# A change to a kernel

A Trainium2 kernel in raw Bass. Each change is traced through the code before it is run; then its result is given, and at the end why.

## The inputs

From the reference program:

~~~python
kernel_name = 'mk_adaln_ffn_d1_seqx_r4_291817'
_drawn_inputs = setup_inputs
def setup_inputs(seed: int=0):
    np.random.seed(seed)
    _w = jnp.asarray
    def _rec_inputs():
        import jax
        import jax.numpy as jnp
        _rk = jax.random.key(seed)
        x = 7.22e-05 + 1 * jax.random.normal(jax.random.fold_in(_rk, 1), (2, 1024, 256), jnp.float32)
        _lenS = 1024 - jax.random.randint(jax.random.fold_in(_rk, 7), (2,), 0, max(1, 1024 // 4) + 1, jnp.int32)
        _lenS2 = 1024 - jax.random.randint(jax.random.fold_in(_rk, 8), (2,), 0, max(1, 1024 // 4) + 1, jnp.int32)
        cond_8 = jax.random.uniform(jax.random.fold_in(_rk, 11), (2, 8), jnp.float32, 0.0, 0.999837)
        return (x, cond_8)
    x, cond_8 = _rec_inputs()
    def _L0_cond_setup():
        import jax, jax.numpy as jnp
        import numpy as np
        key = jax.random.key(seed)
        k1, k2, k3, k4, k5 = jax.random.split(key, 5)
        B, N, T, O, G = (32, 64, 256, 256, 8)
        x = jax.random.normal(k1, (B, N, T), dtype=jnp.float32)
        y = jax.random.uniform(k2, (B, G), dtype=jnp.float32)
        weight = jax.random.normal(k3, (G, O, T), dtype=jnp.float32) * (1.0 / np.sqrt(T))
        mask = jax.random.uniform(k4, (O, T), dtype=jnp.float32)
        bias = jax.random.normal(k5, (O,), dtype=jnp.float32)
        return {'x': x, 'y': y, 'weight': weight, 'mask': mask, 'bias': bias}
    _L0_cond_all = _L0_cond_setup()
    _L0_cond_in = {k: v for k, v in _L0_cond_all.items() if k in ('weight', 'mask', 'bias')}
    del _L0_cond_all
    def _L0_ffn_setup():
        import jax, jax.numpy as jnp
        import numpy as np
        B, S, D, H, E = (4, 512, 256, 1024, 8)
        key = jax.random.key(seed)
        ks = jax.random.split(key, 8)
        s_d = 1.0 / np.sqrt(D)
        s_h = 1.0 / np.sqrt(H)
        return {'x': jax.random.normal(ks[0], (B, S, D), dtype=jnp.float32), 'gate_w': jax.random.uniform(ks[1], (E, D), jnp.float32, -s_d, s_d), 'gate_b': jax.random.uniform(ks[2], (E,), jnp.float32, -s_d, s_d), 'w1': jax.random.uniform(ks[3], (E, H, D), jnp.float32, -s_d, s_d), 'b1': jax.random.uniform(ks[4], (E, H), jnp.float32, -s_d, s_d), 'w2': jax.random.uniform(ks[5], (E, D, H), jnp.float32, -s_h, s_h), 'b2': jax.random.uniform(ks[6], (E, D), jnp.float32, -s_h, s_h)}
    _L0_ffn_all = _L0_ffn_setup()
    _L0_ffn_in = {k: v for k, v in _L0_ffn_all.items() if k in ('gate_w', 'gate_b', 'w1', 'b1', 'w2', 'b2')}
    del _L0_ffn_all
    return {'x': x, 'cond_8': cond_8, 'L0_cond_weight': _L0_cond_in['weight'], 'L0_cond_mask': _L0_cond_in['mask'], 'L0_cond_bias': _L0_cond_in['bias'], 'L0_ffn_gate_w': _L0_ffn_in['gate_w'], 'L0_ffn_gate_b': _L0_ffn_in['gate_b'], 'L0_ffn_w1': _L0_ffn_in['w1'], 'L0_ffn_b1': _L0_ffn_in['b1'], 'L0_ffn_w2': _L0_ffn_in['w2'], 'L0_ffn_b2': _L0_ffn_in['b2']}
def setup_inputs(seed=0):
    import zlib
    import numpy as np
    out = dict(_drawn_inputs(seed))
    spreads = {}
    factors = {'L0_ffn_b1': 4.216, 'L0_ffn_b2': 3.278}
    for name, (base, spread) in spreads.items():
        noise = np.random.default_rng([zlib.crc32(name.encode()), seed]).standard_normal(out[name].shape)
        drawn = base * np.exp(spread * noise) if base else spread * noise
        out[name] = jnp.asarray(drawn.astype(out[name].dtype))
    for name, factor in factors.items():
        out[name] = (out[name] * factor).astype(out[name].dtype)
    return out
~~~

## The kernel

This version passes the check below. Parts that the changes do not touch are left out, as marked.

~~~python
from contextlib import ExitStack
import concourse.bass as bass
from concourse import mybir
ALU = mybir.AluOpType
ACT = mybir.ActivationFunctionType
AX = mybir.AxisListType
F32 = mybir.dt.float32
F16 = mybir.dt.float16
BF16 = mybir.dt.bfloat16
I32 = mybir.dt.int32
P = 128
B, S, D = 2, 1024, 256
E, H, G = 8, 1024, 8
TOK = B * S
TT = TOK // P
TPB = S // P
KD = D // P
# ... lines 18 to 31 stand in the diff
RING = 4
HALF = KH * P // 2
LOOPS = (SLOT_TILES - 3) // RING
assert SLOT_TILES == 3 + RING * LOOPS
def build(nc, x_t, x_rows, cond_y, cond_w, cond_mask, cond_bias, gate_t, gate_b, w_all, b1_t, b2, out):
    xf_rows = nc.dram_tensor("xf_rows", [TOK, D], F32, kind="Internal").ap()
    with ExitStack() as ctx:
        def sb(name, shape, dt=F32):
            return ctx.enter_context(nc.sbuf_tensor(name, shape, dt))
        def sem(name):
            return ctx.enter_context(nc.semaphore(name))
        wsp = sb("wsp", [P, (CHUNKS + AHEAD) * 2 * CH], F16)
        def place32(n):
            return wsp[:, bass.ds(n * 2 * CH, 2 * CH)].bitcast(F32)
        def hi_of(n):
            return wsp[:, bass.ds(n * 2 * CH, CH)]
        def lo_of(n):
            return wsp[:, bass.ds(n * 2 * CH + CH, CH)]
        at = (CHUNKS + AHEAD - 2 * CPE) * 2 * CH
# ... lines 51 to 64 stand in the diff
        hT = sb("hT", [P, 2, 2, KH * P], F16)
        products = hT[:, :, :, :].rearrange("p b a n -> p (b a n)").bitcast(F32).rearrange("p (r n) -> p r n", n=CW)
        b2_all = sb("b2_all", [P, E, D])
        y_all = sb("y_all", [P, B * G])
# ... lines 69 to 75 stand in the diff
        ident = sb("ident", [P, P])
        ones = sb("ones", [P, P])
        before = sb("before", [P, P], BF16)
        ones_h = sb("ones_h", [P, P], BF16)
# ... lines 80 to 87 stand in the diff
        pick = sb("pick", [P, TT, E])
        first = sb("first", [P, TT])
        oh = sb("oh", [P, E, TT], BF16)
        count = sb("count", [P, E])
        per_tile = sb("per_tile", [P, E * TT])
        upto = sb("upto", [P, E, TT])
        padded_i = sb("padded_i", [P, 2, E], I32)
        padded = sb("padded", [P, E])
        ends = sb("ends", [P, E])
        offs = sb("offs", [P, 3, E])
        place = sb("place", [P, E, TT])
        slot_f = sb("slot_f", [P, TT])
        slot_i = sb("slot_i", [P, 3, TT], I32)
        slot_lo = sb("slot_lo", [P, TT])
        slot_hi = sb("slot_hi", [P, TT])
        sel = sb("sel", [P, TT, ST])
        tok_rhs = sb("tok_rhs", [P, TT, 2 * ST], BF16)
# ... lines 105 to 123 stand in the diff
        ld_cw = [sem(f"ld_cw{n}") for n in range(4)]
        ld_x = [sem(f"ld_x{n}") for n in range(B)]
        ld_chunk = [sem(f"ld_chunk{n}") for n in range(CPE)]
        landed = sem("landed")
        consts = sem("consts")
# ... lines 129 to 134 stand in the diff
        wT_ready = sem("wT_ready")
# ... lines 136 to 142 stand in the diff
        hi_ready = sem("hi_ready")
        lo_pool = sem("lo_pool")
        lo_dve = sem("lo_dve")
        lo_late = sem("lo_late")
        oh_ready = sem("oh_ready")
        rank_ps = sem("rank_ps")
        dve_step = sem("dve_step")
        tok_rhs_ready = sem("tok_rhs_ready")
        tok_ps = sem("tok_ps")
        experts_known = sem("experts_known")
        routed = sem("routed")
        x_in = [sem(f"x_in{n}") for n in range(RING)]
        res_in = [sem(f"res_in{n}") for n in range(RING)]
        stored = [sem(f"stored{n}") for n in range(RING)]
        res_ready = sem("res_ready")
        xT_ps = sem("xT_ps")
        xhi_ready = sem("xhi_ready")
        xlo_ready = sem("xlo_ready")
        w1_ready = sem("w1_ready")
        w2_ready = sem("w2_ready")
        h_ps = sem("h_ps")
        h_sum = sem("h_sum")
        hhi_ready = sem("hhi_ready")
        hlo_ready = sem("hlo_ready")
# ... lines 167 to 194 stand in the diff
            sp.dma_start(y_all[:, :], cond_y.partition_broadcast(P)).then_inc(ld_y, 16)
            for n in range(4):
# ... lines 197 to 203 stand in the diff
                sp.dma_start(place32(e * CPE + q + AHEAD), src).then_inc(ld_chunk[q], 16)
# ... lines 205 to 227 stand in the diff
            g.memset(ident[:, :], 0.0).then_inc(pool_step, 1)
            g.memset(ones_h[:, :], 1.0).then_inc(pool_step, 1)
            pool.wait_ge(pool_step, 2)
            g.affine_select(out=ident[:, :], in_=ident[:, :], compare_op=ALU.not_equal, fill=1.0, base=0,
# ... lines 232 to 244 stand in the diff
                g.iota(t, pattern, base=base, channel_multiplier=cm,
                       allow_small_or_imprecise_dtypes=True).then_inc(consts, 1)
# ... lines 247 to 272 stand in the diff
                if i >= RING:
                    pool.wait_ge(xT_ps, i - RING + 1)
                g.indirect_dma_start(xg[:, i % RING, :], None, xf_rows, token(i),
                                     bounds_check=TOK - 1, oob_is_err=False).then_inc(x_in[i % RING], 16)
            def gather_res(i):
                if i >= RING:
                    pool.wait_ge(stored[i % RING], 16 * (i // RING))
                g.indirect_dma_start(res[:, i % RING, :], None, x_rows, token(i),
                                     bounds_check=TOK - 1, oob_is_err=False).then_inc(res_in[i % RING], 16)
            def add_b2(i):
                e = pool.value_load(tile_expert[0:1, i:i + 1], min_val=0, max_val=E - 1)
                pool.wait_ge(res_in[i % RING], 16 * (i // RING + 1))
                g.tensor_tensor(res[:, i % RING, :], res[:, i % RING, :],
                                b2_all[:, bass.ds(e, 1), :].rearrange("p a n -> p (a n)"), ALU.add).then_inc(res_ready, 1)
            def scatter(i):
                pool.wait_ge(y_ready, i + 1)
                g.indirect_dma_start(out, token(i), res[:, i % RING, :], None,
                                     bounds_check=TOK - 1, oob_is_err=False).then_inc(stored[i % RING], 16)
            pool.wait_ge(pool_step, 4)
            pool.wait_ge(rows_stored, 64)
# ... lines 293 to 297 left out
            pool.wait_ge(experts_known, 1)
            for i in range(SLOT_TILES):
                if i + RING < SLOT_TILES:
                    gather_x(i + RING)
                if i + 1 < SLOT_TILES:
# ... lines 303 to 306 left out
            scatter(SLOT_TILES - 2)
            scatter(SLOT_TILES - 1)
            for n in range(RING):
                pool.wait_ge(stored[n], 16 * ((SLOT_TILES - n + RING - 1) // RING))
        @block.scalar
        def _(act):
            a = nc.scalar
# ... lines 314 to 381 stand in the diff
            v = nc.vector
            step = [0]
            def then(ins):
# ... lines 385 to 390 stand in the diff
                if n % 2 == 0:
                    dve.wait_ge(ld_cw[n // 2], 16)
                if n == 0:
                    then(v.tensor_scalar(acc, condw[:, 0, :], y_all[:, 0:1], None, ALU.mult))
                else:
# ... lines 396 to 433 stand in the diff
                            ALU.is_equal).then_inc(oh_ready, 1)
            dve.wait_ge(rank_ps, 1)
            then(v.tensor_copy(per_tile[:, :], ps_count))
            v.tensor_reduce(count[:, :], per_tile[:, :].rearrange("p (e t) -> p e t", e=E), AX.X, ALU.add)
            upto_f = upto[:, :, :].rearrange("p e t -> p (e t)")
            then(v.tensor_tensor_scan(upto_f, ones[:, 0:E * TT], per_tile[:, :], 0.0, ALU.mult, ALU.add))
            then(v.tensor_scalar(padded_i[:, 0, :], count[:, :], float(P - 1), None, ALU.add))
            then(v.tensor_scalar(padded_i[:, 1, :], padded_i[:, 0, :], -P, None, ALU.bitwise_and))
            then(v.tensor_copy(padded[:, :], padded_i[:, 1, :]))
            v.tensor_tensor(offs[:, 1, :], upto[:, :, TT - 1], count[:, :], ALU.subtract)
            then(v.tensor_tensor_scan(ends[:, :], ones[:, 0:E], padded[:, :], 0.0, ALU.mult, ALU.add))
            then(v.tensor_tensor(offs[:, 0, :], ends[:, :], padded[:, :], ALU.subtract))
            then(v.tensor_tensor(offs[:, 2, :], offs[:, 0, :], offs[:, 1, :], ALU.subtract))
            place_f = place[:, :, :].rearrange("p e t -> p (e t)")
            then(v.tensor_tensor(place_f, upto_f, per_tile[:, :], ALU.subtract))
            then(v.tensor_tensor(place_f, ps_prefix, place_f, ALU.add))
            then(v.tensor_tensor(place[:, :, :], place[:, :, :], offs[:, 2, :].unsqueeze(2).to_broadcast([P, E, TT]), ALU.add))
            then(v.tensor_tensor(place[:, :, :], place[:, :, :], oh[:, :, :], ALU.mult))
            then(v.tensor_reduce(slot_f[:, :], place[:, :, :].rearrange("p e t -> p t e"), AX.X, ALU.add))
            then(v.tensor_copy(slot_i[:, 0, :], slot_f[:, :]))
            v.tensor_scalar(slot_i[:, 1, :], slot_i[:, 0, :], P - 1, None, ALU.bitwise_and)
            then(v.tensor_scalar(slot_i[:, 2, :], slot_i[:, 0, :], 7, None, ALU.logical_shift_right))
            v.tensor_copy(slot_lo[:, :], slot_i[:, 1, :])
            then(v.tensor_copy(slot_hi[:, :], slot_i[:, 2, :]))
            then(v.tensor_tensor(sel[:, :, :], tile_no[:, :].unsqueeze(1).to_broadcast([P, TT, ST]),
                                 slot_hi[:, :].unsqueeze(2).to_broadcast([P, TT, ST]), ALU.is_equal))
            v.tensor_scalar(tok_rhs[:, :, 0:ST], sel[:, :, :], part_no[:, 0:1], None, ALU.mult)
            v.tensor_tensor(tok_rhs[:, :, ST:2 * ST], sel[:, :, :],
# ... lines 462 to 498 stand in the diff
                    h = ps_h[b][q].rearrange("p (k n) -> p k n", k=4)
                    v.tensor_tensor(h, h, bias, ALU.add).then_inc(h_sum, 1)
            def h_lo(i, b):
                for q in range(2):
                    dve.wait_ge(hhi_ready, 2 * i + q + 1)
                    v.scalar_tensor_tensor(hT[:, b, 1, q * HALF:(q + 1) * HALF], ps_h[b][q], 0.0,
                                           hT[:, b, 0, q * HALF:(q + 1) * HALF], ALU.max, ALU.subtract).then_inc(hlo_ready, 1)
            def y_out(i, b, r):
                dve.wait_ge(y_ps, i + 1)
# ... lines 508 to 528 stand in the diff
        @block.tensor
        def _(pe):
            t_ = nc.tensor
            def turn_w(b):
                pe.wait_ge([wbot0_ready, wbot1_ready][b], 1)
                for kt in range(KD):
                    for ko in range(KD):
                        last = t_.transpose(ps_wT[b][:, kt * D + ko * P:kt * D + ko * P + P],
                                            wbot[:, b, ko, kt * P:kt * P + P], ident[:, :])
                last.then_inc(wT_ps, 1)
            def fold_gate(b):
                for kt in range(KD):
# ... lines 541 to 576 stand in the diff
            last.then_inc(tok_ps, 1)
            pe.wait_ge(routed, 1)
            pe.wait_ge(experts_known, 1)
            def turn_x(i, b, r, turn):
                pe.wait_ge(x_in[r], 16 * turn)
                if late(i, 1):
                    pe.wait_ge(xlo_ready, i)
                for k in range(KD):
                    last = t_.transpose(ps_xT[:, k * P:(k + 1) * P], xg[:, r, k * P:(k + 1) * P], ident[:, :])
                last.then_inc(xT_ps, 1)
            def layer1(i, b):
                pe.wait_ge(w1_ready, i + 1)
                pe.wait_ge(xlo_ready, i + 1)
                if late(i, 2):
                    pe.wait_ge(hlo_ready, 2 * i - 2)
                for c in range(KH):
                    o = ps_h[b][c // 4][:, (c % 4) * P:(c % 4 + 1) * P]
                    for k in range(KD):
                        for wp, xp in ((0, 0), (0, 1), (1, 0)):
                            w = k * 2 * CH + wp * CH + c * P
                            last = t_.matmul(o, w1s[:, b, w:w + P], xs[:, b, xp, k * P:(k + 1) * P],
                                             start=(k + wp + xp == 0), stop=(k == KD - 1 and wp == 1))
                    if c % 4 == 3:
                        last.then_inc(h_ps, 1)
            def layer2(i, b):
                e = pe.value_load(tile_expert[0:1, bass.ds(i, 1)], min_val=0, max_val=E - 1)
                pe.wait_ge(w2_ready, i + 1)
                pe.wait_ge(hlo_ready, 2 * i + 2)
                if late(i, 2):
                    pe.wait_ge(y_ready, i - 1)
                for c in range(KH):
                    chunk = CPL + c * D // CH
                    low = wsp[:, bass.ds(e * (CPE * 2 * CH) + chunk * 2 * CH + CH + c * D % CH, D)]
                    high = w2s[:, b, c * D:(c + 1) * D]
                    for hp, w in ((0, high), (1, high), (0, low)):
                        last = t_.matmul(ps_y[b], hT[:, b, hp, c * P:(c + 1) * P], w,
# ... lines 613 to 625 stand in the diff
    import numpy as np
    import concourse.bacc as bacc
    from concourse.bass_utils import run_bass_kernel_spmd
    def c(a):
# ... lines 630 to 633 left out
    rows = x.reshape(TOK, D)
    w1_l = w1.transpose(0, 2, 1).reshape(E, KD, P, H).transpose(0, 2, 1, 3).reshape(E, P, D * H // P)
    w2_l = w2.transpose(0, 2, 1).reshape(E, KH, P, D).transpose(0, 2, 1, 3).reshape(E, P, D * H // P)
    arrays = {
        "x_t": c(rows.T.reshape(KD, P, TOK).transpose(1, 0, 2)),
        "x_rows": c(rows),
        "cond_y": c(y.reshape(B * G)),
        "cond_w": c(cw.reshape(4, 2, KD, P, D).transpose(0, 3, 1, 2, 4).reshape(4, P, 2, CW)),
        "cond_mask": c(cm.reshape(KD, P, D).transpose(1, 0, 2).reshape(P, CW)),
# ... lines 643 to 655 left out
~~~

## The check

Each version is built for the chip and then run in the instruction-level simulator with its race detector on. The run must end, and the outputs must be finite and agree with the reference within bounds. A version can fail by a data race, a semaphore race, a deadlock, NaN or inf, wrong values, a read of memory that it has not written, or a refusal by the build. The simulator fills memory that was never written with NaN and refuses most reads of bytes that still belong to an earlier tile.

## Change 1, to the kernel above

~~~diff
--- before.py
+++ after.py
@@ -18,14 +18,14 @@
 KH = H // P
 SLOT_TILES = TOK // P + E - 1
 ST = SLOT_TILES + 1
-RW = D + E
+NT = SLOT_TILES + 3
 CW = KD * D
 CH = 1024
 CPL = D * H // P // CH
 CPE = 2 * CPL
 CHUNKS = E * CPE
 AHEAD = 2
-POOL_FROM, POOL_TO = CPE, 2 * CPE
+POOL_SPLITS = CPE
 EARLY = 2 * CPE
 PER_TILE = 2
 WSCALE = 64.0
@@ -51,14 +51,14 @@
         condw = wsp[:, at:at + CPE * 2 * CH].bitcast(F32).rearrange("p (g n) -> p g n", g=G)
         at += CPE * 2 * CH
         xT = wsp[:, at:at + CPE * 2 * CH].bitcast(F32).rearrange("p (k n) -> p k n", k=KD)
-        stage = sb("stage", [P, TT * RW + 2 * CW + 2 * KD * RW + CW])
-        xfl = stage[:, 0:TT * RW].rearrange("p (t n) -> p t n", n=RW)
-        at = TT * RW
+        stage = sb("stage", [P, TT * D + 5 * CW])
+        xf = stage[:, 0:TT * D].rearrange("p (t n) -> p t n", n=D)
+        at = TT * D
         wbot = stage[:, at:at + 2 * CW].rearrange("p (b k n) -> p b k n", b=B, k=KD)
         oh_slot = stage[:, at:at + TT * P // 2].bitcast(BF16).rearrange("p (t n) -> p t n", t=TT)
         at += 2 * CW
-        rhs = stage[:, at:at + 2 * KD * RW].rearrange("p (b k n) -> p b k n", b=B, k=KD)
-        at += 2 * KD * RW
+        w_t = stage[:, at:at + 2 * CW].rearrange("p (b n) -> p b n", b=B)
+        at += 2 * CW
         mask = stage[:, at:at + CW]
         w1s = stage[:, 0:2 * CPL * CH].bitcast(F16).rearrange("p (b n) -> p b n", b=2)
         w2s = stage[:, 2 * CPL * CH:3 * CPL * CH].bitcast(F16).rearrange("p (b n) -> p b n", b=2)
@@ -69,7 +69,9 @@
         gate = sb("gate", [P, KD, E])
         bias_col = sb("bias_col", [P, KD])
         bias_mat = sb("bias_mat", [P, KD, P])
-        row_bias = sb("row_bias", [P, RW])
+        gate_w = sb("gate_w", [P, B, KD * E])
+        logit_bias = sb("logit_bias", [P, E])
+        logits = sb("logits", [P, TT, E])
         gate_bias = sb("gate_bias", [P, E])
         b1_raw = sb("b1_raw", [P, E, KH])
         b1_s = sb("b1_s", [P, E, KH])
@@ -80,8 +82,8 @@
         iota_r = sb("iota_r", [P, P], BF16)
         e_less_8 = sb("e_less_8", [P, E])
         tile_no = sb("tile_no", [P, ST])
-        tile_at = sb("tile_at", [P, ST])
-        usual_goal = sb("usual_goal", [P, ST])
+        tile_at = sb("tile_at", [P, NT])
+        usual_goal = sb("usual_goal", [P, NT])
         tok_tile = sb("tok_tile", [P, TT])
         part_no = sb("part_no", [P, 1])
         best = sb("best", [P, TT])
@@ -105,19 +107,23 @@
         tok_f = sb("tok_f", [P, 2 * ST])
         tok_sum = sb("tok_sum", [P, ST])
         tok_of_slot = sb("tok_of_slot", [P, ST], I32)
-        past = sb("past", [P, ST, E])
-        tile_e = sb("tile_e", [P, 3, ST])
+        past = sb("past", [P, NT, E])
+        tile_e = sb("tile_e", [P, NT])
+        goal_f = sb("goal_f", [P, 2, NT])
+        packed = sb("packed", [P, 2, ST])
         tile_expert = sb("tile_expert", [P, ST], I32)
-        split_goal = sb("split_goal", [P, ST], I32)
+        tile_plan = sb("tile_plan", [P, ST], I32)
         xg = sb("xg", [P, RING, D])
         res = sb("res", [P, RING, D])
         xs = sb("xs", [P, 2, 2, D], F16)
         psum = ctx.enter_context(nc.psum_tensor("psum", [P, 8, 512], F32))
         ps_prefix, ps_xT = psum[:, 0, 0:E * TT], psum[:, 0, 0:D]
         ps_wT = [psum[:, 1, :], psum[:, 2, :]]
-        ps_gate = [psum[:, 3, 0:(KD + 1) * E], psum[:, 0, 0:KD * E]]
+        ps_gate = [psum[:, 0, 0:KD * E], psum[:, 0, KD * E:2 * KD * E]]
+        ps_gate_bias = psum[:, 0, 2 * KD * E:(2 * KD + 1) * E]
+        ps_logits = psum[:, 3, 0:TT * E]
         ps_count, ps_tok = psum[:, 1, 0:E * TT], psum[:, 2, 0:2 * ST]
-        ps_rows = [psum[:, 4 + n, 0:RW] for n in range(4)]
+        ps_rows = [psum[:, 4 + n, 0:D] for n in range(4)]
         ps_h = [[psum[:, 1 + 2 * n + q, :] for q in range(2)] for n in range(2)]
         ps_y = [psum[:, 5 + n, 0:D] for n in range(2)]
         ld_y, ld_mask, ld_small, ld_b1, ld_b2 = map(sem, ["ld_y", "ld_mask", "ld_small", "ld_b1", "ld_b2"])
@@ -129,6 +135,7 @@
         pool_step = sem("pool_step")
         product_ready = sem("product_ready")
         cond_sum = sem("cond_sum")
+        raw_scaled = sem("raw_scaled")
         wbot0_ready = sem("wbot0_ready")
         wbot1_ready = sem("wbot1_ready")
         wT_ps = sem("wT_ps")
@@ -136,7 +143,8 @@
         bias_mat_ready = sem("bias_mat_ready")
         b1_ready = sem("b1_ready")
         gate_ps = sem("gate_ps")
-        rhs_ready = sem("rhs_ready")
+        gate_w_ready = sem("gate_w_ready")
+        logits_ps = sem("logits_ps")
         rows_ps = sem("rows_ps")
         rows_ready = sem("rows_ready")
         rows_stored = sem("rows_stored")
@@ -167,28 +175,34 @@
         y_ps = sem("y_ps")
         y_ready = sem("y_ready")
         N_CONST = 10
+        RANKS_AFTER = 2
+        HIGH_AFTER = (1, 3, 6, 10)
         def late(i, n):
             return not isinstance(i, int) or i >= n
-        def split_until(eng, a, split):
-            goal = eng.value_load(split_goal[0:1, bass.ds(a, 1)], min_val=0, max_val=CHUNKS - EARLY)
-            done = 0
-            if late(a, 1):
-                done = eng.value_load(split_goal[0:1, bass.ds(a - 1, 1)], min_val=0, max_val=CHUNKS - EARLY)
-            more = goal - done
-            with eng.If(more > 0):
-                with eng.Fori(0, more) as m:
-                    split(nc.s_assert_within(done + m, 0, CHUNKS - EARLY - 1, skip_runtime_bounds_check_because=
-                                             "done + m < goal, which is at most CHUNKS - EARLY"))
-            with eng.Else():
-                eng.nop()
-        def slot_tiles(eng, tile):
-            tile(0, 0, 0, 1)
-            tile(1, 1, 1, 1)
+        class Plan:
+            def __init__(self, eng, i):
+                word = eng.value_load(tile_plan[0:1, bass.ds(i + 1, 1)], min_val=0, max_val=(1 << 16) - 1)
+                self.expert, self.next_expert = word & 7, (word >> 3) & 7
+                self.goal, self.next_goal = (word >> 6) & 31, word >> 11
+            def split(self, eng, split, start=None):
+                done = self.goal if start is None else start
+                goal = self.next_goal if start is None else self.goal
+                more = goal - done
+                with eng.If(more > 0):
+                    with eng.Fori(0, more) as m:
+                        split(nc.s_assert_within(done + m, 0, CHUNKS - EARLY - 1, skip_runtime_bounds_check_because=
+                                                 "done + m < goal, which is at most CHUNKS - EARLY"))
+                with eng.Else():
+                    eng.nop()
+        def slot_tiles(eng, tile, plans=True):
+            plan = tile(0, 0, 0, 1, plans and Plan(eng, 0))
+            tile(1, 1, 1, 1, plan)
             with eng.Fori(0, LOOPS) as j:
+                plan = plans and Plan(eng, RING * j + 2)
                 for u in range(RING):
-                    tile(RING * j + 2 + u, u % 2, (2 + u) % RING, j + 1 + (2 + u) // RING)
+                    plan = tile(RING * j + 2 + u, u % 2, (2 + u) % RING, j + 1 + (2 + u) // RING, plan)
             i = SLOT_TILES - 1
-            tile(i, i % 2, i % RING, i // RING + 1)
+            tile(i, i % 2, i % RING, i // RING + 1, plans and Plan(eng, i))
         block = ctx.enter_context(nc.Block())
         @block.sync
         def _(sp):
@@ -197,7 +211,7 @@
                 sp.dma_start(condw[:, 2 * n:2 * n + 2, :], cond_w[n]).then_inc(ld_cw[n], 16)
                 if n == 0:
                     sp.dma_start(mask, cond_mask).then_inc(ld_mask, 16)
-            def load_x(b):
+            for b in range(B):
                 sp.dma_start(xT[:, :, b * S:(b + 1) * S], x_t[:, :, b * S:(b + 1) * S]).then_inc(ld_x[b], 16)
             def load_chunk(e, q):
                 src = w_all[bass.ds(e, 1), :, q * CH:(q + 1) * CH].rearrange("o p n -> (o p) n")
@@ -205,23 +219,39 @@
             def confirm(q, turn):
                 sp.wait_ge(ld_chunk[q], 16 * turn)
                 sp.sem_inc(landed, 1)
-            load_x(0)
-            for q in range(CPE):
-                load_chunk(0, q)
-            load_x(1)
             def load_expert(e):
-                for q in range(CPE):
-                    confirm(q, e)
-                    load_chunk(e, q)
-            with sp.Fori(1, E - 2) as e:
-                load_expert(e)
+                confirm(2, e)
+                load_chunk(e, 0)
+                confirm(3, e)
+                load_chunk(e, 1)
+                confirm(0, e + 1)
+                load_chunk(e, 2)
+                confirm(1, e + 1)
+                load_chunk(e, 3)
+            def store_rows(n):
+                sp.wait_ge(rows_ready, 4 * n + 4)
+                sp.dma_start(xf_rows[4 * n * P:(4 * n + 4) * P, :].rearrange("(t p) d -> p t d", p=P),
+                             xf[:, 4 * n:4 * n + 4, :]).then_inc(rows_stored, 16)
+            load_chunk(0, 0)
+            load_chunk(0, 1)
+            confirm(0, 1)
+            load_chunk(0, 2)
+            confirm(1, 1)
+            load_chunk(0, 3)
+            load_expert(1)
+            store_rows(0)
+            load_expert(2)
+            for n in range(1, TT // 4):
+                store_rows(n)
+            sp.wait_ge(x_in[1], 16)
             sp.wait_ge(wbot0_ready, 1)
             sp.wait_ge(wbot1_ready, 1)
-            load_expert(E - 2)
             sp.wait_ge(rows_ps, TT)
-            load_expert(E - 1)
-            for q in range(CPE):
-                confirm(q, E)
+            sp.wait_ge(rows_stored, 16 * TT // 4)
+            with sp.Fori(3, E) as e:
+                load_expert(e)
+            confirm(2, E)
+            confirm(3, E)
         @block.gpsimd
         def _(pool):
             g = nc.gpsimd
@@ -232,13 +262,10 @@
                             pattern=[[-1, P]], channel_multiplier=1).then_inc(consts, 1)
             g.memset(ones[:, :], 1.0).then_inc(consts, 1)
             acc = wbot[:, 1, :, :].rearrange("p k n -> p (k n)")
-            step = 2
-            for n in range(1, G):
+            for n in range(1, 4):
                 pool.wait_ge(product_ready, n + 1)
-                g.tensor_tensor(acc, products[:, 0, :] if n == 1 else acc, products[:, n % 4, :], ALU.add).then_inc(cond_sum, 1)
+                g.tensor_tensor(acc, products[:, 0, :] if n == 1 else acc, products[:, n, :], ALU.add).then_inc(cond_sum, 1)
                 pool.wait_ge(cond_sum, n)
-            pool.wait_ge(ld_mask, 16)
-            g.tensor_tensor(acc, acc, mask, ALU.mult).then_inc(wbot1_ready, 1)
             g.affine_select(out=before[:, :], in_=ones_h[:, :], compare_op=ALU.is_gt, fill=0.0, base=0,
                             pattern=[[1, P]], channel_multiplier=-1).then_inc(consts, 1)
             def iota(t, pattern, base=0, cm=0):
@@ -247,26 +274,18 @@
             iota(iota_r[:, :], [[1, P]])
             iota(e_less_8[:, :], [[1, E]], base=-E)
             iota(tile_no[:, :], [[1, ST]])
-            iota(tile_at[:, :], [[P, ST]])
+            iota(tile_at[:, :], [[P, NT]], base=-P)
             iota(tok_tile[:, :], [[1, TT]], base=-TT)
             iota(part_no[:, :], [[0, 1]], cm=1)
-            iota(usual_goal[:, :], [[PER_TILE, ST]])
+            iota(usual_goal[:, :], [[PER_TILE, NT]], base=-PER_TILE)
             g.memset(xg[:, :, :], 0.0).then_inc(pool_step, 1)
             g.memset(res[:, :, :], 0.0).then_inc(pool_step, 1)
-            def store_rows(n):
-                pool.wait_ge(rows_ready, 4 * n + 4)
-                pool.dma_start(xf_rows[4 * n * P:(4 * n + 4) * P, :].rearrange("(t p) d -> p t d", p=P),
-                               xfl[:, 4 * n:4 * n + 4, 0:D]).then_inc(rows_stored, 16)
-            for n in range(3):
-                store_rows(n)
-            for m, n in enumerate(range(POOL_FROM, POOL_TO)):
+            for n in range(POOL_SPLITS):
                 pool.wait_ge(hi_ready, n + 1)
                 raw = place32(n + AHEAD)
-                g.tensor_scalar(raw, raw, WSCALE, 1.0, ALU.mult, ALU.mult).then_inc(cond_sum, 1)
-                pool.wait_ge(cond_sum, G + m)
-                g.tensor_tensor(lo_of(n), raw, hi_of(n), ALU.subtract).then_inc(lo_pool if n < EARLY - AHEAD else lo_late, 1)
-                if m == 0:
-                    store_rows(3)
+                g.tensor_scalar(raw, raw, WSCALE, 1.0, ALU.mult, ALU.mult).then_inc(raw_scaled, 1)
+                pool.wait_ge(raw_scaled, n + 1)
+                g.tensor_tensor(lo_of(n), raw, hi_of(n), ALU.subtract).then_inc(lo_pool, 1)
             def token(i):
                 return bass.IndirectOffsetOnAxis(ap=tok_of_slot[:, i:i + 1], axis=0)
             def gather_x(i):
@@ -314,68 +333,73 @@
             act.dma_start(gate[:, :, :], gate_t).then_inc(ld_small, 16)
             act.dma_start(bias_col[:, :], cond_bias.rearrange("(k p) -> p k", p=P),
                           allow_slow_non_contiguous=True).then_inc(ld_small, 16)
-            act.dma_start(row_bias[:, 0:D], cond_bias.partition_broadcast(P)).then_inc(ld_small, 16)
             act.dma_start(gate_bias[:, :], gate_b.partition_broadcast(P)).then_inc(ld_small, 16)
             act.dma_start(b1_raw[:, :, :], b1_t).then_inc(ld_b1, 16)
             act.dma_start(b2_all[:, :, :], b2.partition_broadcast(P)).then_inc(ld_b2, 16)
             act.wait_ge(ld_y, 16)
-            for n in range(G):
+            for n in range(4):
                 if n % 2 == 0:
                     act.wait_ge(ld_cw[n // 2], 16)
-                if n >= 4:
-                    act.wait_ge(cond_sum, max(n - 4, 1))
-                a.mul(products[:, n % 4, :], condw[:, n, :], y_all[:, G + n:G + n + 1]).then_inc(product_ready, 1)
-            act.wait_ge(wT_ps, 1)
-            a.copy(rhs[:, 0, :, 0:D], ps_wT[0].rearrange("p (k n) -> p k n", k=KD)).then_inc(wT_ready, 1)
+                a.mul(products[:, n, :], condw[:, n, :], y_all[:, G + n:G + n + 1]).then_inc(product_ready, 1)
             act.wait_ge(ld_b1, 16)
             a.mul(b1_s[:, :, :], b1_raw[:, :, :], WSCALE).then_inc(b1_ready, 1)
-            act.wait_ge(wT_ps, 2)
-            a.copy(rhs[:, 1, :, 0:D], ps_wT[1].rearrange("p (k n) -> p k n", k=KD)).then_inc(wT_ready, 1)
+            for b in range(B):
+                act.wait_ge(wT_ps, b + 1)
+                a.copy(w_t[:, b, :], ps_wT[b]).then_inc(wT_ready, 1)
             def high(n):
                 act.wait_ge(landed, n + 1)
-                if n >= POOL_FROM + AHEAD:
-                    act.wait_ge(lo_pool, n - AHEAD + 1 - POOL_FROM)
+                if n >= POOL_SPLITS + AHEAD:
+                    act.wait_ge(lo_dve, n - AHEAD + 1 - POOL_SPLITS)
                 elif n >= AHEAD:
-                    act.wait_ge(lo_dve, n - AHEAD + 1)
+                    act.wait_ge(lo_pool, n - AHEAD + 1)
                 a.mul(hi_of(n), place32(n + AHEAD), WSCALE).then_inc(hi_ready, 1)
+            for t in range(TT):
+                act.wait_ge(rows_ps, t + 1)
+                a.copy(xf[:, t, :], ps_rows[t % 4]).then_inc(rows_ready, 1)
+                if t in HIGH_AFTER:
+                    high(HIGH_AFTER.index(t))
             def high_late(m):
                 act.wait_ge(landed, m + EARLY + 1)
                 act.wait_ge(lo_late, m + 1)
                 a.mul(hi_of(m + EARLY), place32(m + EARLY + AHEAD), WSCALE).then_inc(hi_ready, 1)
-            for n in range(EARLY):
+            for n in range(len(HIGH_AFTER), EARLY):
                 high(n)
             act.wait_ge(experts_known, 1)
-            def w2_copy(i, b):
-                e = act.value_load(tile_expert[0:1, bass.ds(i, 1)], min_val=0, max_val=E - 1)
-                goal = act.value_load(split_goal[0:1, bass.ds(i, 1)], min_val=0, max_val=CHUNKS - EARLY)
-                act.wait_ge(hi_ready, goal + EARLY)
+            def w2_copy(i, b, plan):
+                act.wait_ge(hi_ready, plan.goal + EARLY)
                 if late(i, 2):
                     act.wait_ge(y_ps, i - 1)
-                src = wsp[:, bass.ds(e * (CPE * 2 * CH) + CPL * 2 * CH, CPL * 2 * CH)].rearrange(
+                src = wsp[:, bass.ds(plan.expert * (CPE * 2 * CH) + CPL * 2 * CH, CPL * 2 * CH)].rearrange(
                     "p (c a n) -> p c a n", c=CPL, a=2)[:, :, 0, :]
                 a.copy(w2s[:, b, :].rearrange("p (c n) -> p c n", c=CPL), src).then_inc(w2_ready, 1)
             def x_hi(i, b):
                 act.wait_ge(xT_ps, i + 1)
                 if late(i, 2):
                     act.wait_ge(h_ps, 2 * i - 2)
-                a.copy(xs[:, b, 0, :], ps_xT).then_inc(xhi_ready, 1)
+                for k in range(KD):
+                    last = a.activation(xs[:, b, 0, k * P:(k + 1) * P], ps_xT[:, k * P:(k + 1) * P], ACT.Identity,
+                                        bias=bias_col[:, k:k + 1])
+                last.then_inc(xhi_ready, 1)
             def h_hi(i, b):
                 if late(i, 2):
                     act.wait_ge(y_ps, i - 1)
                 for q in range(2):
                     act.wait_ge(h_sum, 2 * i + q + 1)
                     a.activation(hT[:, b, 0, q * HALF:(q + 1) * HALF], ps_h[b][q], ACT.Relu).then_inc(hhi_ready, 1)
-            split_until(act, 0, high_late)
+            plan = Plan(act, -1)
+            plan.split(act, high_late, start=0)
             x_hi(0, 0)
-            split_until(act, 1, high_late)
-            def tile(i, b, r, turn):
+            plan.split(act, high_late)
+            def tile(i, b, r, turn, plan):
                 last = isinstance(i, int) and i == SLOT_TILES - 1
                 if not last:
                     x_hi(i + 1, 1 - b)
-                w2_copy(i, b)
+                w2_copy(i, b, plan)
                 if not last:
-                    split_until(act, i + 2, high_late)
+                    plan.split(act, high_late)
+                    plan = Plan(act, i + 1)
                 h_hi(i, b)
+                return plan
             slot_tiles(act, tile)
         @block.vector
         def _(dve):
@@ -385,6 +409,11 @@
                 ins.then_inc(dve_step, 1)
                 step[0] += 1
                 dve.wait_ge(dve_step, step[0])
+            dve.wait_ge(ld_small, 48)
+            dve.wait_ge(consts, 2)
+            for k in range(KD):
+                last = v.tensor_scalar(bias_mat[:, k, :], ones[:, :], bias_col[:, k:k + 1], None, ALU.mult)
+            last.then_inc(bias_mat_ready, 1)
             dve.wait_ge(ld_y, 16)
             acc = wbot[:, 0, :, :].rearrange("p k n -> p (k n)")
             for n in range(G):
@@ -396,38 +425,34 @@
                     then(v.scalar_tensor_tensor(acc, condw[:, n, :], y_all[:, n:n + 1], acc, ALU.mult, ALU.add))
             dve.wait_ge(ld_mask, 16)
             v.tensor_tensor(acc, acc, mask, ALU.mult).then_inc(wbot0_ready, 1)
-            dve.wait_ge(ld_small, 64)
-            dve.wait_ge(consts, 2)
-            for k in range(KD):
-                last = v.tensor_scalar(bias_mat[:, k, :], ones[:, :], bias_col[:, k:k + 1], None, ALU.mult)
-            last.then_inc(bias_mat_ready, 1)
-            dve.wait_ge(gate_ps, 1)
-            v.tensor_copy(rhs[:, 0, :, D:RW], ps_gate[0][:, 0:KD * E].rearrange("p (k e) -> p k e", k=KD)).then_inc(rhs_ready, 1)
-            then(v.tensor_tensor(row_bias[:, D:RW], ps_gate[0][:, KD * E:], gate_bias[:, :], ALU.add))
+            acc = wbot[:, 1, :, :].rearrange("p k n -> p (k n)")
+            dve.wait_ge(cond_sum, 3)
+            for n in range(4, G):
+                then(v.scalar_tensor_tensor(acc, condw[:, n, :], y_all[:, G + n:G + n + 1], acc, ALU.mult, ALU.add))
+            v.tensor_tensor(acc, acc, mask, ALU.mult).then_inc(wbot1_ready, 1)
+            for b in range(B):
+                dve.wait_ge(gate_ps, b + 1)
+                v.tensor_copy(gate_w[:, b, :], ps_gate[b]).then_inc(gate_w_ready, 1)
+            v.tensor_tensor(logit_bias[:, :], ps_gate_bias, gate_bias[:, :], ALU.add).then_inc(dve_step, 1)
+            step[0] += 1
             def low(n):
                 dve.wait_ge(hi_ready, n + 1)
                 v.scalar_tensor_tensor(lo_of(n), place32(n + AHEAD), WSCALE, hi_of(n),
-                                       ALU.mult, ALU.subtract).then_inc(lo_dve, 1)
+                                       ALU.mult, ALU.subtract).then_inc(lo_dve if n < EARLY - AHEAD else lo_late, 1)
             def low_late(m):
                 dve.wait_ge(hi_ready, m + EARLY + 1)
                 v.scalar_tensor_tensor(lo_of(m + EARLY), place32(m + EARLY + AHEAD), WSCALE, hi_of(m + EARLY),
                                        ALU.mult, ALU.subtract).then_inc(lo_late, 1)
-            for t in range(TT):
-                if t == TPB - 2:
-                    dve.wait_ge(gate_ps, 2)
-                    v.tensor_copy(rhs[:, 1, :, D:RW], ps_gate[1].rearrange("p (k e) -> p k e", k=KD)).then_inc(rhs_ready, 1)
-                dve.wait_ge(rows_ps, t + 1)
-                v.tensor_tensor(xfl[:, t, :], ps_rows[t % 4], row_bias[:, :], ALU.add).then_inc(rows_ready, 1)
-                if t in (8, 10, 12, 14):
-                    low((t - 8) // 2)
-            logits = xfl[:, :, D:RW]
             def over_e(t):
                 return t.unsqueeze(2).to_broadcast([P, TT, E])
             e_bc = e_less_8[:, :].unsqueeze(1).to_broadcast([P, TT, E])
-            dve.wait_ge(rows_ready, TT)
+            dve.wait_ge(logits_ps, 1)
+            dve.wait_ge(dve_step, step[0])
+            then(v.tensor_tensor(logits[:, :, :], ps_logits.rearrange("p (t e) -> p t e", e=E),
+                                 logit_bias[:, :].unsqueeze(1).to_broadcast([P, TT, E]), ALU.add))
             dve.wait_ge(consts, N_CONST)
-            then(v.tensor_reduce(best[:, :], logits, AX.X, ALU.max))
-            then(v.tensor_tensor(pick[:, :, :], logits, over_e(best[:, :]), ALU.is_equal))
+            then(v.tensor_reduce(best[:, :], logits[:, :, :], AX.X, ALU.max))
+            then(v.tensor_tensor(pick[:, :, :], logits[:, :, :], over_e(best[:, :]), ALU.is_equal))
             then(v.tensor_tensor(pick[:, :, :], pick[:, :, :], e_bc, ALU.mult))
             then(v.tensor_reduce(first[:, :], pick[:, :, :], AX.X, ALU.min))
             v.tensor_tensor(oh[:, :, :].rearrange("p e t -> p t e"), e_bc, over_e(first[:, :]),
@@ -462,37 +487,42 @@
                             tok_tile[:, :].unsqueeze(2).to_broadcast([P, TT, ST]), ALU.mult).then_inc(tok_rhs_ready, 1)
             for t in range(TT):
                 v.tensor_scalar(oh_slot[:, t, :], iota_r[:, :], slot_lo[:, t:t + 1], None, ALU.is_equal).then_inc(tok_rhs_ready, 1)
-            then(v.tensor_tensor(past[:, :, :], ends[:, :].unsqueeze(1).to_broadcast([P, ST, E]),
-                                 tile_at[:, :].unsqueeze(2).to_broadcast([P, ST, E]), ALU.is_le))
-            then(v.tensor_reduce(tile_e[:, 0, :], past[:, :, :], AX.X, ALU.add))
-            then(v.tensor_scalar(tile_e[:, 1, :], tile_e[:, 0, :], float(E - 1), None, ALU.min))
+            then(v.tensor_tensor(past[:, :, :], ends[:, :].unsqueeze(1).to_broadcast([P, NT, E]),
+                                 tile_at[:, :].unsqueeze(2).to_broadcast([P, NT, E]), ALU.is_le))
+            then(v.tensor_reduce(tile_e[:, :], past[:, :, :], AX.X, ALU.add))
+            then(v.tensor_scalar(tile_e[:, :], tile_e[:, :], float(E - 1), None, ALU.min))
+            v.tensor_copy(tile_expert[:, :], tile_e[:, 1:1 + ST])
+            then(v.tensor_scalar(goal_f[:, 0, :], tile_e[:, :], float(CPE), float(CPE - EARLY), ALU.mult, ALU.add))
+            then(v.tensor_tensor(goal_f[:, 0, :], goal_f[:, 0, :], usual_goal[:, :], ALU.max))
+            then(v.tensor_scalar(goal_f[:, 1, :], goal_f[:, 0, :], float(CHUNKS - EARLY), 0.0, ALU.min, ALU.max))
+            v.scalar_tensor_tensor(packed[:, 0, :], tile_e[:, 1:1 + ST], 8.0, tile_e[:, 0:ST], ALU.mult, ALU.add)
+            then(v.scalar_tensor_tensor(packed[:, 1, :], goal_f[:, 1, 2:2 + ST], 32.0, goal_f[:, 1, 1:1 + ST], ALU.mult, ALU.add))
+            then(v.scalar_tensor_tensor(tile_plan[:, :], packed[:, 1, :], 64.0, packed[:, 0, :], ALU.mult, ALU.add))
+            v.nop().then_inc(experts_known, 1)
             dve.wait_ge(tok_ps, 1)
             then(v.tensor_copy(tok_f[:, :], ps_tok))
             then(v.scalar_tensor_tensor(tok_sum[:, :], tok_f[:, ST:2 * ST], float(P), tok_f[:, 0:ST], ALU.mult, ALU.add))
             v.tensor_scalar(tok_of_slot[:, :], tok_sum[:, :], float(TOK), None, ALU.add).then_inc(routed, 1)
-            v.tensor_copy(tile_expert[:, :], tile_e[:, 1, :])
-            then(v.tensor_scalar(tile_e[:, 2, :], tile_e[:, 1, :], float(CPE), float(CPE - EARLY), ALU.mult, ALU.add))
-            then(v.tensor_tensor(tile_e[:, 0, :], tile_e[:, 2, :], usual_goal[:, :], ALU.max))
-            v.tensor_scalar(split_goal[:, :], tile_e[:, 0, :], float(CHUNKS - EARLY), None, ALU.min).then_inc(experts_known, 1)
+            for n in range(POOL_SPLITS, EARLY):
+                low(n)
             dve.wait_ge(experts_known, 1)
             dve.wait_ge(routed, 1)
             dve.wait_ge(b1_ready, 1)
             dve.wait_ge(rows_stored, 64)
             dve.wait_ge(tok_ps, 1)
-            def expert(i):
-                return dve.value_load(tile_expert[0:1, bass.ds(i, 1)], min_val=0, max_val=E - 1)
-            def w1_copy(i, b):
-                e = expert(i)
-                goal = dve.value_load(split_goal[0:1, bass.ds(i, 1)], min_val=0, max_val=CHUNKS - EARLY)
-                dve.wait_ge(lo_late, goal + AHEAD)
+            def w1_copy(i, b, plan):
+                dve.wait_ge(lo_late, plan.goal + AHEAD)
                 if late(i, 2):
                     dve.wait_ge(h_ps, 2 * i - 2)
-                v.tensor_copy(w1s[:, b, :], wsp[:, bass.ds(e * (CPE * 2 * CH), CPL * 2 * CH)]).then_inc(w1_ready, 1)
+                v.tensor_copy(w1s[:, b, :], wsp[:, bass.ds(plan.next_expert * (CPE * 2 * CH), CPL * 2 * CH)]).then_inc(w1_ready, 1)
             def x_lo(i, b):
                 dve.wait_ge(xhi_ready, i + 1)
-                v.tensor_tensor(xs[:, b, 1, :], ps_xT, xs[:, b, 0, :], ALU.subtract).then_inc(xlo_ready, 1)
-            def add_b1(i, b):
-                e = expert(i)
+                for k in range(KD):
+                    last = v.scalar_tensor_tensor(xs[:, b, 1, k * P:(k + 1) * P], ps_xT[:, k * P:(k + 1) * P],
+                                                  bias_col[:, k:k + 1], xs[:, b, 0, k * P:(k + 1) * P],
+                                                  ALU.add, ALU.subtract)
+                last.then_inc(xlo_ready, 1)
+            def add_b1(i, b, e):
                 for q in range(2):
                     dve.wait_ge(h_ps, 2 * i + q + 1)
                     bias = b1_s[:, bass.ds(e, 1), q * 4:q * 4 + 4].rearrange("p o k -> p (o k)").unsqueeze(2).to_broadcast([P, 4, P])
@@ -508,21 +538,25 @@
                 dve.wait_ge(res_ready, i + 1)
                 v.scalar_tensor_tensor(res[:, r, :], ps_y[b], 1.0 / (WSCALE * WSCALE), res[:, r, :],
                                        ALU.mult, ALU.add).then_inc(y_ready, 1)
-            split_until(dve, 0, low_late)
-            w1_copy(0, 0)
+            plan = Plan(dve, -1)
+            plan.split(dve, low_late, start=0)
+            w1_copy(0, 0, plan)
             x_lo(0, 0)
-            split_until(dve, 1, low_late)
-            def tile(i, b, r, turn):
+            plan.split(dve, low_late)
+            def tile(i, b, r, turn, plan):
                 last = isinstance(i, int) and i == SLOT_TILES - 1
+                expert = plan.expert
                 if not last:
-                    w1_copy(i + 1, 1 - b)
+                    w1_copy(i + 1, 1 - b, plan)
                     x_lo(i + 1, 1 - b)
                 if late(i, 2):
                     y_out(i - 2, b, (r - 2) % RING)
                 if not last:
-                    split_until(dve, i + 2, low_late)
-                add_b1(i, b)
+                    plan.split(dve, low_late)
+                    plan = Plan(dve, i + 1)
+                add_b1(i, b, expert)
                 h_lo(i, b)
+                return plan
             slot_tiles(dve, tile)
             for i in (SLOT_TILES - 2, SLOT_TILES - 1):
                 y_out(i, i % 2, i % RING)
@@ -541,36 +575,48 @@
                     for ko in range(KD):
                         last = t_.matmul(ps_gate[b][:, kt * E:(kt + 1) * E], wbot[:, b, ko, kt * P:kt * P + P],
                                          gate[:, ko, :], start=(ko == 0), stop=(ko == KD - 1))
-                if b == 0:
+                if b == 1:
                     for ko in range(KD):
-                        last = t_.matmul(ps_gate[0][:, KD * E:], bias_mat[:, ko, :], gate[:, ko, :],
+                        last = t_.matmul(ps_gate_bias, bias_mat[:, ko, :], gate[:, ko, :],
                                          start=(ko == 0), stop=(ko == KD - 1))
                 last.then_inc(gate_ps, 1)
-            pe.wait_ge(consts, 2)
-            turn_w(0)
-            pe.wait_ge(ld_small, 64)
-            pe.wait_ge(bias_mat_ready, 1)
-            fold_gate(0)
-            for t in range(TT):
-                b = t // TPB
-                if t == TPB - 2:
-                    turn_w(1)
-                    fold_gate(1)
+            def rows(t):
+                if t == 0:
+                    pe.wait_ge(ld_x[0], 16)
                 if t % TPB == 0:
-                    pe.wait_ge(ld_x[b], 16)
-                    pe.wait_ge(wT_ready, b + 1)
-                    pe.wait_ge(rhs_ready, b + 1)
+                    pe.wait_ge(wT_ready, t // TPB + 1)
                 if t >= 4:
                     pe.wait_ge(rows_ready, t - 3)
                 for k in range(KD):
-                    last = t_.matmul(ps_rows[t % 4], xT[:, k, t * P:(t + 1) * P], rhs[:, b, k, :],
-                                     start=(k == 0), stop=(k == KD - 1))
+                    last = t_.matmul(ps_rows[t % 4], xT[:, k, t * P:(t + 1) * P],
+                                     w_t[:, t // TPB, k * D:(k + 1) * D], start=(k == 0), stop=(k == KD - 1))
                 last.then_inc(rows_ps, 1)
+            def gate_logits(b):
+                pe.wait_ge(ld_x[b], 16)
+                pe.wait_ge(gate_w_ready, b + 1)
+                for t in range(b * TPB, (b + 1) * TPB):
+                    for k in range(KD):
+                        last = t_.matmul(ps_logits[:, t * E:(t + 1) * E], xT[:, k, t * P:(t + 1) * P],
+                                         gate_w[:, b, k * E:(k + 1) * E], start=(k == 0), stop=(k == KD - 1))
+                return last
+            pe.wait_ge(consts, 2)
+            turn_w(0)
+            pe.wait_ge(ld_small, 48)
+            pe.wait_ge(bias_mat_ready, 1)
+            fold_gate(0)
+            turn_w(1)
+            fold_gate(1)
+            gate_logits(0)
+            gate_logits(1).then_inc(logits_ps, 1)
+            for t in range(RANKS_AFTER):
+                rows(t)
             pe.wait_ge(oh_ready, 1)
             pe.wait_ge(consts, N_CONST)
             oh_f = oh[:, :, :].rearrange("p e t -> p (e t)")
             t_.matmul(ps_prefix, before[:, :], oh_f, start=True, stop=True)
             t_.matmul(ps_count, ones_h[:, :], oh_f, start=True, stop=True).then_inc(rank_ps, 1)
+            for t in range(RANKS_AFTER, TT):
+                rows(t)
             for t in range(TT):
                 pe.wait_ge(tok_rhs_ready, t + 2)
                 last = t_.matmul(ps_tok, oh_slot[:, t, :], tok_rhs[:, t, :], start=(t == 0), stop=(t == TT - 1))
@@ -613,13 +659,13 @@
                                          start=(c == 0 and w is high and hp == 0), stop=(c == KH - 1 and w is low))
                 last.then_inc(y_ps, 1)
             turn_x(0, 0, 0, 1)
-            def tile(i, b, r, turn):
+            def tile(i, b, r, turn, plan=None):
                 if not (isinstance(i, int) and i == SLOT_TILES - 1):
                     turn_x(i + 1, 1 - b, (r + 1) % RING, turn + (1 if r == RING - 1 else 0))
                 layer1(i, b)
                 if late(i, 1):
                     layer2(i - 1, 1 - b)
-            slot_tiles(pe, tile)
+            slot_tiles(pe, tile, plans=False)
             layer2(SLOT_TILES - 1, (SLOT_TILES - 1) % 2)
 def kernel(x, cond_8, L0_cond_weight, L0_cond_mask, L0_cond_bias, L0_ffn_gate_w, L0_ffn_gate_b,
            L0_ffn_w1, L0_ffn_b1, L0_ffn_w2, L0_ffn_b2):
~~~

### Trace

1. The hunks in order.
 - Constants: `RW` goes; `NT` = 26, `ST` = 24, `POOL_SPLITS` = 4.
 - `stage`: `xf`, `wbot`/`oh_slot`, `w_t`, `mask`. New `gate_w`, `logit_bias`, `logits`, `goal_f`, `packed`, `tile_plan`.
 - PSUM: both `ps_gate` and `ps_gate_bias` go to bank 0, `ps_logits` to bank 3.
 - Semaphores: `raw_scaled`, `gate_w_ready`, `logits_ps`.
 - `Plan` packs two experts and two goals into one word.
 - SP: staggered chunk loads, and it stores the rows.
 - Pool: sums three products and splits chunks 0..3.
 - ACT: copies `w_t` and the rows; `x_hi` adds the bias.
 - DVE: finishes `wbot` 1, builds the logits, moves `experts_known` ahead of `tok_ps`.
 - PE: both gate folds and the logits come before the rows, with the rank matmuls after two row tiles.

2. Space. `stage` goes from 4224+1024+1056+512 = 6816 words to 4096+2560 = 6656. `row_bias` (264 words) goes; `gate_w`, `logit_bias` and `logits` add 32+8+128 words, and the plan arrays a few hundred bytes. Growth is negligible.

3. Do the stage aliases collide? `w1s` covers words 0..4095 (`xf`); DVE waits `rows_stored` 64 first. `w2s` covers 4096..6143, which holds `oh_slot` and `w_t`. ACT now sees `experts_known` before `tok_ps`, but `x_hi(0, 0)` waits `xT_ps` 1, which follows all token matmuls on PE, and `w2_copy` comes later. `oh_slot` overwrites `wbot` after DVE has waited `gate_ps` 2. These aliases close.

4. Chunk loads. SP confirms chunks 0 and 1, loads 2 and 3, then `load_expert(1)` confirms 2, 3, 4, 5 in turn. Each `ld_chunk[q]` has one DMA in flight, and `landed` follows chunk order. After `load_expert(2)` it is 10; the last value is 32. `condw` sits in places 26..29 and `xT` in 30..33; loads from expert 3 on follow `wbot1_ready`, `rows_ps` 16 and `rows_stored` 64. Products read by ACT are ordered through Pool, `cond_sum` 3 and DVE.

5. Can SP block the splits for ever? ACT's early chunks need `landed` at most 8, which arrives before the x_in[1] wait. `gather_x(1)` needs stored rows and routing, neither needing a later chunk. `store_rows(0)` needs `rows_ready` 4; ACT meets `high(0)` and `high(1)` before that, with `landed` already 6. No cycle appears in printed lines. The lines with the first gathers are left out.

6. Splits. `high(2)`..`high(5)` wait `lo_pool` 1..4; `high(6)` and `high(7)` wait `lo_dve` 1 and 2 from `low(4)` and `low(5)`. `low(6)` and `low(7)` bring `lo_late` to 2 = `AHEAD`. Late chunk m = 0 waits `lo_late` 1, chunk 6. DVE reading Pool's low halves is ordered through `lo_pool` 4, `high(5)` and `hi_ready` 6. The counts agree.

7. Plan indices. Index k of `tile_e` means tile k-1. Word i+1 gives expert i, expert i+1, goal i+1, goal i+2. `Plan(-1)` reads word 0: next expert = tile 0, goal = goal(0), next goal = goal(1). A middle trip, tile 6, splits goal(7) to goal(8). The last read is word 23, inside 24, and `goal_f` slice 2:26 fits `NT`. The largest word is 7+56+24*64+24*2048 = 50751, under 65536 and exact in fp32. The expert field is at most 7. The loop reads its plan afresh on every trip.

8. Bias and gate. `ld_small` gets three DMAs, 48. Rows now lack the bias, and after the transpose partition p of half k is column k*128+p, matching `bias_col[:, k:k + 1]`; `x_lo` adds the same value. ACT's read of `bias_col` follows PE's wait on `ld_small`. `logit_bias` increments `dve_step`, which is waited before the logits add. Unused slots of the first `RING` tiles hold only bias, and no unused slot is scattered.

9. `v.nop().then_inc(experts_known, 1)`: a nop is no completion signal, as the Trainium skill warns in its PSUM page. The preceding `then` has waited for `tile_plan`'s completion, and `tile_expert` precedes several waited DVE instructions in a FIFO engine, so the readers are covered.

10. Bank 0 in the fold phase. PE runs `turn_w(0)`, `fold_gate(0)`, `turn_w(1)`, `fold_gate(1)`. The fold writes `ps_gate[b]`: b = 0 columns 0..15, b = 1 columns 16..31, then bias columns 32..39, all bank 0. DVE, after issuing the instruction that increments `wbot1_ready`, does `dve.wait_ge(gate_ps, b + 1)` and `v.tensor_copy(gate_w[:, b, :], ps_gate[b])`. For b = 0 the wait is met by the first fold. Does PE wait for that copy before `fold_gate(1)`? `turn_w(1)` waits only `wbot1_ready`, incremented before the copy; `fold_gate` contains no wait; `gate_w_ready` is first waited in `gate_logits(0)`, after the second fold. Nothing orders the DVE read of bank 0 against PE writes to it.

11. Does anything excuse that? The bytes are disjoint, but the Trainium skill's PSUM page says two engines on one bank and quadrant collide even at different columns, and asks for semaphores by bank. Before the change `ps_gate[0]` was in bank 3 and `ps_gate[1]` in bank 0. By time, four fp32 transposes separate `wbot1_ready` from the second fold while the copy takes 16 columns, so an actual overlap is unlikely; a detector that works from ordering would still report it.

12. Other banks. `ps_count` in bank 1 follows `wT_ready` 1 through `rows(0)`; `ps_tok` in bank 2 follows `wT_ready` 2 through `rows(8)`; `ps_prefix` in bank 0 follows `oh_ready`, after all DVE gate reads. `ps_logits` is read after both halves finish. Row banks 4..7 are guarded by `rows_ready`. These close.

13. Weighing. Counts, plan words, aliases and waits hold. The one open place is the bank 0 copy of `ps_gate[0]` against `fold_gate(1)`, present on every schedule as a missing order though only possible as a timed overlap. The forecast is a PSUM bank conflict reported as a data race, with real doubt because the accesses may lie apart in time.

Verdict before the run: it fails with a data race (chance of passing: 45 in 100).

### Result

The version failed with a data race.

~~~text
PsumBankConflict: PSUM bank conflict (core 0): PE WRITE(psum) and the earlier DVE READ(psum) both use PSUM bank 0, partitions 0-31, and nothing orders them: the earlier instruction is DVE instruction #17 and engine PE is only synchronized with DVE instructions through #16.
Prior Instruction I-1758 : DVE TensorCopy wait:S[gate_ps]>=1 out=[dt.float32@gate_w_set:[[32, 128], [1, 16]]] in=[dt.float32@psum_set:[[4096, 128], [1, 16]]]  update:S[gate_w_ready]++1
Current Instruction I-2778 :  PE Matmult out=[dt.float32@psum_set+16:[[4096, 128], [1, 8]]] in=[dt.float32@gate_set:[[16, 128], [1, 8]], dt.float32@stage_set+4608:[[6656, 128], [1, 128]]] start_tensor_calc=True stop_tensor_calc=False tile_size=(128, 128) tile_position=(0, 0) 
~~~

## Trying a fix

Step 10 found this: the DVE TensorCopy is the copy of `ps_gate[0]`, columns 0..15; the PE Matmult at psum+16 opens `fold_gate(1)`. PE knows DVE only through #16; the copy is #17. PE must wait for `gate_w_ready` 1 before that fold.

~~~diff
--- before.py
+++ after.py
@@ -606,4 +606,5 @@
             fold_gate(0)
             turn_w(1)
+            pe.wait_ge(gate_w_ready, 1)
             fold_gate(1)
             gate_logits(0)
~~~

The first copy needs only `gate_ps` 1, which PE gives before the new wait, so no cycle arises. The second increment of `gate_w_ready` follows `gate_ps` 2 and hence the wait, so the count cannot race. Both later bank 0 reads precede `oh_ready`, which PE awaits before `ps_prefix`. The check stopped early, so plan words, late splits and left-out Pool lines remain the doubt. Chance of passing: 80 in 100.

The patched version passed the check.

The pass confirms that the added wait clears the check, but not on a chip: the patched version was not run there. The patch cures the fault and gives up only the copy's overlap with the second fold. Bank 3, idle until `gate_logits(0)`, was another place for `ps_gate[0]`. The forecast's "needs only `gate_ps` 1" is false: DVE first finishes `wbot` 1, which `turn_w(1)` awaits, so no cycle arises.

## Why change 1 failed

Two engines' accesses to PSUM are kept apart by bank and quadrant, not by address: the message and the Trainium skill's PSUM page both rest on that. Before the change `ps_gate[0]` stood in bank 3, so its copy shared no bank with the second fold.

The page says an overlap raises `PSUM_COLLISION` on a chip and can corrupt the read. The four transposes that stand between order nothing, and no run on a chip is printed.

The trace in hindsight. The forecast was right, by the right cause. Step 10 decided it, and step 11 supplied the bank rule despite disjoint columns.

Step 1 is false in "sums three products": Pool makes three adds over four products, `products[:, 0, :]` to `products[:, 3, :]`.

Step 2 is false in "Growth": by the printed sizes, `stage` and `row_bias` give back 424 words and the new and resized arrays take 242, so the total falls.

Step 4 is false in "Products read by ACT": ACT reads `condw` and writes `products`, which Pool reads.

Step 5 is false in "ACT meets `high(0)` and `high(1)` before that": the copy at t = 3 raises `rows_ready` to 4 and `high(1)` follows it; only `high(0)` comes before.

Step 5 also leaves the first gathers to left-out lines. Step 8's "hold only bias" speaks of the first `RING` tiles; what an unused slot holds later rests on how an out-of-bounds gather treats a reused ring slot, which is not printed.

The result settles step 11's doubt: this detector goes by order, not time. The trace named no second fault, and the patched version showed none.

To carry over. When two engines use PSUM regions in one bank, check every pair of their accesses to the same quadrant, reads and writes alike and whatever the columns: the second must come after a wait, direct or through other engines, that is met only once the first has completed.
